# First pair's adaptive gain and shift moved from a DRAM broadcast consumed by the Pool engine to a TensorE row broadcast consumed by VectorE during setup

A Trainium2 kernel in raw Bass, reviewed for correctness before it was run.

## The reference

~~~python
import numpy as np
import jax
import jax.numpy as jnp
def _softmax(x, axis=-1):
    return jax.nn.softmax(x, axis=axis)
def _gelu(x):
    return jax.nn.gelu(x, approximate=True)
def _silu(x):
    return jax.nn.silu(x)
def _sigmoid(x):
    return jax.nn.sigmoid(x)
def _layernorm(x, axis=-1, eps=1e-05):
    m = jnp.mean(x, axis=axis, keepdims=True)
    v = jnp.var(x, axis=axis, keepdims=True)
    return (x - m) / jnp.sqrt(v + eps)
def _scatter_add(tgt, idx, src, axis=0):
    return tgt.at[idx].add(src)
def _segment_sum(src, seg, n):
    return jax.ops.segment_sum(src, seg, n)
kernel_name = 'mk_cond_seq_d1_seqx_r2_598c37'
def setup_inputs(seed: int=0):
    np.random.seed(seed)
    _w = jnp.asarray
    def _rec_inputs():
        import jax
        import jax.numpy as jnp
        _rk = jax.random.key(seed)
        x = -0.0005207 + 1.001 * jax.random.normal(jax.random.fold_in(_rk, 1), (64, 128, 512), jnp.float32)
        _lenS = 128 - jax.random.randint(jax.random.fold_in(_rk, 7), (64,), 0, max(1, 128 // 4) + 1, jnp.int32)
        _lenS2 = 128 - jax.random.randint(jax.random.fold_in(_rk, 8), (64,), 0, max(1, 128 // 4) + 1, jnp.int32)
        itok_B_34_63 = jax.random.randint(jax.random.fold_in(_rk, 12), (64,), 34, 64, jnp.int32)
        fside_Bx16xSxS_0 = -1.47943e-05 + 1.00017 * jax.random.normal(jax.random.fold_in(_rk, 13), (64, 16, 128, 128), jnp.float32)
        _validS = jnp.arange(128)[None, :] < _lenS[:, None]
        _validS2 = jnp.arange(128)[None, :] < _lenS2[:, None]
        _causal = jnp.tril(jnp.ones((128, 128), dtype=bool))
        mask_Bx1xSxS_bk0 = jnp.logical_not(jnp.broadcast_to(_validS[:, None, None, :], (64, 1, 128, 128)))
        return (x, itok_B_34_63, fside_Bx16xSxS_0, mask_Bx1xSxS_bk0)
    x, itok_B_34_63, fside_Bx16xSxS_0, mask_Bx1xSxS_bk0 = _rec_inputs()
    def _L0_cond_setup():
        import jax, jax.numpy as jnp
        import numpy as np
        import math
        D_MODEL = 512
        N_HEAD = 16
        HEAD_DIM = D_MODEL // N_HEAD
        D_FF = 2048
        NUM_STEPS = 100.0
        RESCALE = 4000.0
        EPS = 1e-05
        def _sin_emb(t):
            half = D_MODEL // 2
            x = t.astype(jnp.float32) / NUM_STEPS * RESCALE
            freqs = jnp.exp(jnp.arange(half, dtype=jnp.float32) * (-math.log(10000.0) / (half - 1)))
            e = x[:, None] * freqs[None, :]
            return jnp.concatenate([jnp.sin(e), jnp.cos(e)], axis=-1)
        def _ln(x):
            m = jnp.mean(x, axis=-1, keepdims=True)
            v = jnp.var(x, axis=-1, keepdims=True)
            return (x - m) / jnp.sqrt(v + EPS)
        def _gelu2(x):
            return x * jax.nn.sigmoid(1.702 * x)
        key = jax.random.key(seed)
        ks = jax.random.split(key, 24)
        B, S, D, F = (4, 256, D_MODEL, D_FF)
        std = 0.02
        inp = {'src': jax.random.normal(ks[0], (B, S, D), dtype=jnp.float32), 'src_mask': jax.random.randint(ks[1], (B, 1, S, S), 0, 2).astype(bool), 'timestep': jax.random.randint(ks[2], (B,), 0, 100, dtype=jnp.int32), 'attention_bias': jax.random.normal(ks[3], (B, N_HEAD, S, S), dtype=jnp.float32), 'W_ada': jax.random.normal(ks[4], (D, 2 * D), dtype=jnp.float32) * std, 'b_ada': jnp.zeros((2 * D,), dtype=jnp.float32), 'Wq': jax.random.normal(ks[5], (D, D), dtype=jnp.float32) * std, 'bq': jnp.zeros((D,), dtype=jnp.float32), 'Wk': jax.random.normal(ks[6], (D, D), dtype=jnp.float32) * std, 'bk': jnp.zeros((D,), dtype=jnp.float32), 'Wv': jax.random.normal(ks[7], (D, D), dtype=jnp.float32) * std, 'bv': jnp.zeros((D,), dtype=jnp.float32), 'Wo': jax.random.normal(ks[8], (D, D), dtype=jnp.float32) * std, 'bo': jnp.zeros((D,), dtype=jnp.float32), 'W1': jax.random.normal(ks[9], (D, F), dtype=jnp.float32) * std, 'b1': jnp.zeros((F,), dtype=jnp.float32), 'W2': jax.random.normal(ks[10], (F, D), dtype=jnp.float32) * std, 'b2': jnp.zeros((D,), dtype=jnp.float32), 'g2': jnp.ones((D,), dtype=jnp.float32), 'beta2': jnp.zeros((D,), dtype=jnp.float32)}
        return inp
    _L0_cond_all = _L0_cond_setup()
    _L0_cond_in = {k: v for k, v in _L0_cond_all.items() if k in ('W_ada', 'b_ada', 'Wq', 'bq', 'Wk', 'bk', 'Wv', 'bv', 'Wo', 'bo', 'W1', 'b1', 'W2', 'b2', 'g2', 'beta2')}
    del _L0_cond_all
    return {'x': x, 'itok_B_34_63': itok_B_34_63, 'fside_Bx16xSxS_0': fside_Bx16xSxS_0, 'mask_Bx1xSxS_bk0': mask_Bx1xSxS_bk0, 'L0_cond_W_ada': _L0_cond_in['W_ada'], 'L0_cond_b_ada': _L0_cond_in['b_ada'], 'L0_cond_Wq': _L0_cond_in['Wq'], 'L0_cond_bq': _L0_cond_in['bq'], 'L0_cond_Wk': _L0_cond_in['Wk'], 'L0_cond_bk': _L0_cond_in['bk'], 'L0_cond_Wv': _L0_cond_in['Wv'], 'L0_cond_bv': _L0_cond_in['bv'], 'L0_cond_Wo': _L0_cond_in['Wo'], 'L0_cond_bo': _L0_cond_in['bo'], 'L0_cond_W1': _L0_cond_in['W1'], 'L0_cond_b1': _L0_cond_in['b1'], 'L0_cond_W2': _L0_cond_in['W2'], 'L0_cond_b2': _L0_cond_in['b2'], 'L0_cond_g2': _L0_cond_in['g2'], 'L0_cond_beta2': _L0_cond_in['beta2']}
def reference(x, itok_B_34_63, fside_Bx16xSxS_0, mask_Bx1xSxS_bk0, L0_cond_W_ada, L0_cond_b_ada, L0_cond_Wq, L0_cond_bq, L0_cond_Wk, L0_cond_bk, L0_cond_Wv, L0_cond_bv, L0_cond_Wo, L0_cond_bo, L0_cond_W1, L0_cond_b1, L0_cond_W2, L0_cond_b2, L0_cond_g2, L0_cond_beta2):
    import jax
    import jax.numpy as jnp
    def _L0_cond_ref(src, src_mask, timestep, attention_bias, W_ada, b_ada, Wq, bq, Wk, bk, Wv, bv, Wo, bo, W1, b1, W2, b2, g2, beta2):
        import jax, jax.numpy as jnp
        import numpy as np
        import math
        D_MODEL = 512
        N_HEAD = 16
        HEAD_DIM = D_MODEL // N_HEAD
        D_FF = 2048
        NUM_STEPS = 100.0
        RESCALE = 4000.0
        EPS = 1e-05
        def _sin_emb(t):
            half = D_MODEL // 2
            x = t.astype(jnp.float32) / NUM_STEPS * RESCALE
            freqs = jnp.exp(jnp.arange(half, dtype=jnp.float32) * (-math.log(10000.0) / (half - 1)))
            e = x[:, None] * freqs[None, :]
            return jnp.concatenate([jnp.sin(e), jnp.cos(e)], axis=-1)
        def _ln(x):
            m = jnp.mean(x, axis=-1, keepdims=True)
            v = jnp.var(x, axis=-1, keepdims=True)
            return (x - m) / jnp.sqrt(v + EPS)
        def _gelu2(x):
            return x * jax.nn.sigmoid(1.702 * x)
        B, S, D = src.shape
        emb = jax.nn.silu(_sin_emb(timestep)) @ W_ada + b_ada
        scale, shift = jnp.split(emb[:, None, :], 2, axis=-1)
        x = _ln(src) * (1.0 + scale) + shift
        q = (x @ Wq + bq).reshape(B, S, N_HEAD, HEAD_DIM).transpose(0, 2, 1, 3)
        k = (x @ Wk + bk).reshape(B, S, N_HEAD, HEAD_DIM).transpose(0, 2, 1, 3)
        v = (x @ Wv + bv).reshape(B, S, N_HEAD, HEAD_DIM).transpose(0, 2, 1, 3)
        scores = jnp.einsum('bhqd,bhkd->bhqk', q / math.sqrt(HEAD_DIM), k)
        scores = scores + attention_bias
        scores = jnp.where(src_mask, -jnp.inf, scores.astype(jnp.float32))
        probs = jax.nn.softmax(scores, axis=-1).astype(v.dtype)
        ctx = jnp.einsum('bhqk,bhkd->bhqd', probs, v)
        ctx = ctx.transpose(0, 2, 1, 3).reshape(B, S, D)
        x = x + (ctx @ Wo + bo)
        h = _ln(x) * g2 + beta2
        ff = _gelu2(h @ W1 + b1) @ W2 + b2
        return x + ff
    x = _L0_cond_ref(x, mask_Bx1xSxS_bk0, itok_B_34_63, fside_Bx16xSxS_0, L0_cond_W_ada, L0_cond_b_ada, L0_cond_Wq, L0_cond_bq, L0_cond_Wk, L0_cond_bk, L0_cond_Wv, L0_cond_bv, L0_cond_Wo, L0_cond_bo, L0_cond_W1, L0_cond_b1, L0_cond_W2, L0_cond_b2, L0_cond_g2, L0_cond_beta2)
    return x
_drawn_inputs = setup_inputs
def setup_inputs(seed=0):
    import zlib
    import numpy as np
    out = dict(_drawn_inputs(seed))
    spreads = {'L0_cond_b_ada': (0.0, 0.1),
     'L0_cond_bq': (0.0, 0.8),
     'L0_cond_bk': (0.0, 0.8),
     'L0_cond_bv': (0.0, 0.1),
     'L0_cond_bo': (0.0, 0.1),
     'L0_cond_b1': (0.0, 0.1),
     'L0_cond_b2': (0.0, 0.1),
     'L0_cond_g2': (1.0, 0.2),
     'L0_cond_beta2': (0.0, 0.36)}
    factors = {'L0_cond_Wq': 8.0, 'L0_cond_Wk': 8.0}
    for name, (base, spread) in spreads.items():
        noise = np.random.default_rng([zlib.crc32(name.encode()), seed]).standard_normal(out[name].shape)
        drawn = base * np.exp(spread * noise) if base else spread * noise
        out[name] = jnp.asarray(drawn.astype(out[name].dtype))
    for name, factor in factors.items():
        out[name] = (out[name] * factor).astype(out[name].dtype)
    return out
~~~

## The kernel before

This version passed the check below.

Parts that the change does not touch are left out, as marked.

~~~python
import math
from collections import namedtuple
from contextlib import ExitStack
import numpy as np
import concourse.bass as bass
from concourse import mybir
F32 = mybir.dt.float32
F32R = mybir.dt.float32r
I32 = mybir.dt.int32
U8 = mybir.dt.uint8
ACT = mybir.ActivationFunctionType
ALU = mybir.AluOpType
P = 128
EPS = 1e-5
NUM_STEPS, RESCALE = 100.0, 4000.0
LOWEST = -3.0e38
ROUND = 1.5 * 2.0**23
TWO_PI = 2.0 * math.pi
PI_A = 6.28125
PI_B = float(np.float32(np.round((TWO_PI - PI_A) * 2**20) / 2**20))
PI_C = TWO_PI - PI_A - PI_B
DMA = 16
# ... lines 23 to 26 left out
def variance(dve, st, part, mean, ve, stats_ok, done, var_ready, n, rows):
# ... lines 28 to 33 left out
    dve.tensor_tensor(part[:, 3, :], part[:, 0, :], part[:, 0, :], ALU.mult)
    dve.tensor_scalar(mean, part[:, 2, :], 0.5, None, ALU.mult).then_inc(done, 1)
    at_least(dve, done, n * 3 + 2)
    dve.scalar_tensor_tensor(out=part[:, 0, :], in0=part[:, 3, :], scalar=half / 2.0, in1=part[:, 1, :],
                             op0=ALU.mult, op1=ALU.add).then_inc(done, 1)
    at_least(dve, done, n * 3 + 3)
    dve.tensor_scalar(ve, part[:, 0, :], 1.0 / rows, EPS, ALU.mult, ALU.add).then_inc(var_ready, 1)
def split(dve, hi, lo, of, hi_sem, done, n):
    dve.tensor_copy(hi, of).then_inc(hi_sem, 1)
    at_least(dve, hi_sem, n + 1)
    dve.tensor_tensor(lo, of, hi.bitcast(F32), ALU.subtract).then_inc(done, 1)
class FirstNorm:
    def __init__(self, nc, ctx, hold, x, ident, psX):
        sb = lambda name, shape, dt=F32: ctx.enter_context(nc.sbuf_tensor(name, shape, dt))
        sem = lambda name: hold.enter_context(nc.semaphore(name))
        B, _, DM = x.shape
        self.DM, self.CH, self.ident, self.psX = DM, DM // P, ident, psX
        self.rows = x.rearrange("b s n -> s b n")
        self.xin, self.xn = sb("xin", [P, 2, 2, DM]), sb("xn", [P, 2, DM])
        self.xres, self.adab = sb("xres", [P, 4, 2, DM]), sb("adab", [P, 2, 2 * DM])
        self.st, self.part = sb("st", [P, 2, 6]), sb("part", [P, 4, 2])
        self.mean, self.ve, self.rstd, self.expo = sb("mean", [P, 2]), sb("ve", [P, 2]), sb("rstd", [P, 2]), sb("expo", [P, 2])
        self.xT = [[sb(f"xT{u}_{n}", [P, self.CH, 2 * P], F32R) for n in ("hi", "lo")] for u in range(2)]
        self.x_in = [sem(f"x_in{u}") for u in range(2)]
        self.bn_done, self.part_done, self.var_ready, self.rstd_ready, self.xn_ready = (
            sem("bn_done"), sem("part_done"), sem("var_ready"), sem("rstd_ready"), sem("xn_ready"))
        self.adab_in = [sem(f"adab_in{b}") for b in range(2)]
        self.res_half, self.res_ready = sem("res_half"), sem("res_ready")
        self.xt_done, self.x_hi, self.x_split = sem("xt_done"), sem("x_hi"), sem("x_split")
        self.w_low = {n: sem(f"w{n}_low") for n in "vkq"}
        self.offsets_ready = sem("offsets_ready")
    def load(self, sp, q, u):
        at_least(sp, self.xn_ready, (q - 1) * 2)
        sp.dma_start(self.xin[:, u, :, :], self.rows[:, bass.ds(q * 2, 2), :]).then_inc(self.x_in[u], DMA)
    def load_gains(self, sp, ada_rows, q, b):
        at_least(sp, self.res_ready, (q - 1) * 2 + (b + 1))
        sp.dma_start(self.adab[:, b, :], ada_rows[bass.ds(q * 2 + b, 1), :].to_broadcast([P, 2 * self.DM])).then_inc(self.adab_in[b], DMA)
    def statistics(self, dve, q, u):
        at_least(dve, self.x_in[u], ((q - u) // 2 + 1) * DMA)
        for b in range(2):
            dve.bn_stats(self.st[:, b, :], self.xin[:, u, b, :]).then_inc(self.bn_done, 1)
    def spread(self, dve, q):
        at_least(dve, self.xn_ready, q * 2)
        at_least(dve, self.rstd_ready, q)
        variance(dve, self.st, self.part, self.mean[:, :], self.ve[:, :], (self.bn_done, q * 2 + 2),
                 self.part_done, self.var_ready, q, self.DM)
    def root(self, pool, q):
        at_least(pool, self.var_ready, q + 1)
        pool.tensor_tensor(self.rstd[:, :], self.ve[:, :], self.expo[:, :], ALU.pow).then_inc(self.rstd_ready, 1)
    def normalize(self, dve, q, u, b):
        at_least(dve, self.rstd_ready, q + 1)
        at_least(dve, self.res_half, q * 2 + (b - 1))
        dve.tensor_scalar(self.xn[:, b, :], self.xin[:, u, b, :], self.mean[:, b:b + 1], self.rstd[:, b:b + 1],
                          ALU.subtract, ALU.mult).then_inc(self.xn_ready, 1)
    def residual(self, pool, q, slot, b):
        out = self.xres[:, slot, b, :]
        at_least(pool, self.xn_ready, q * 2 + (b + 1))
        at_least(pool, self.adab_in[b], (q + 1) * DMA)
        pool.tensor_tensor(out, self.xn[:, b, :], self.adab[:, b, 0:self.DM], ALU.mult).then_inc(self.res_half, 1)
        at_least(pool, self.res_half, q * 2 + (b + 1))
        pool.tensor_tensor(out, out, self.adab[:, b, self.DM:], ALU.add).then_inc(self.res_ready, 1)
    def transpose(self, pe, q, slot, b):
        at_least(pe, self.res_ready, q * 2 + (b + 1))
        at_least(pe, self.x_split, q * 2 + b)
        for c in range(self.CH):
            last = pe.transpose(self.psX[:, c, :], self.xres[:, slot, b, c * P:(c + 1) * P], self.ident[:, :])
        last.then_inc(self.xt_done, 1)
    def high(self, act, q, u, b):
        at_least(act, self.xt_done, q * 2 + (b + 1))
        act.activation(self.xT[u][0][:, :, b * P:(b + 1) * P], self.psX[:, :, :], ACT.Copy).then_inc(self.x_hi, 1)
    def low(self, dve, q, u, b):
# ... lines 105 to 108 left out
A_TYPE = ((4, 0, ALU.add, 3), (5, 4, ALU.subtract, 1), (6, 1, ALU.subtract, 0), (7, 2, ALU.subtract, 5))
B_TYPE = ((4, 0, ALU.subtract, 1), (5, 3, ALU.subtract, 4), (6, 3, ALU.subtract, 0), (7, 2, ALU.subtract, 5))
FACTOR = {1: (0, 0), 2: (1, 1), 3: (6, 2), 4: (2, 6), 5: (3, 3), 6: (4, 4), 7: (5, 5)}
RAW, COMBINED = slice(0, 3), slice(3, 7)
# ... lines 113 to 126 left out
class SecondNorm:
    def __init__(self, nc, ctx, hold, resid, ident, psX, NB, FF, r0, r, hTf, T):
        sb = lambda name, shape, dt=F32: ctx.enter_context(nc.sbuf_tensor(name, shape, dt))
        sem = lambda name: hold.enter_context(nc.semaphore(name))
        DM = resid.shape[2]
# ... lines 132 to 143 left out
    def of(self, n):
        return self.r0 if isinstance(n, int) and n == 0 else self.r
    def load(self, sp, n):
        if not isinstance(n, int) or n > 1:
            at_least(sp, self.xt_done, n * 4)
# ... lines 149 to 157 left out
    def root(self, pool, n):
        at_least(pool, self.var_ready, n + 1)
        at_least(pool, self.hn_ready, n * self.NB)
        pool.tensor_tensor(self.rstd[:, :], self.ve[:, :], self.expo[:, :], ALU.pow).then_inc(self.rstd_ready, 1)
    def normalize(self, dve, n, b):
        at_least(dve, self.rstd_ready, n + 1)
        dve.tensor_scalar(self.of(n)[:, b, :], self.of(n)[:, b, :], self.mean[:, b:b + 1], self.rstd[:, b:b + 1],
                          ALU.subtract, ALU.mult).then_inc(self.hn_ready, 1)
    def early(self, n):
        return isinstance(n, int) and n == 0
# ... lines 168 to 202 left out
class Weights:
    AT = (3, 4, 5, 6, 7, 1, 0, 2)
    def __init__(self, nc, hold, d, raw, wc, units, stage, factors):
        sem = lambda name: hold.enter_context(nc.semaphore(name))
# ... lines 207 to 213 left out
        self.f_part, self.f_sums, self.f_out = sem("factor_part"), sem("factor_sums"), sem("factor_out")
    def fetch(self, sp, m, kind, seq, turn):
        if not (isinstance(seq, int) and seq == 0):
            sp.wait_ge(self.f_out, seq * DMA)
        t, done, at = self.stage[:, :, :], self.stage_in[kind], bass.ds(m, 1)
        if kind == 0:
            for q, (a, b) in enumerate(((1, 0), (0, 0), (0, 1), (1, 1))):
                sp.dma_start(t[:, q, :].rearrange("p (c f) -> p c f", c=2).unsqueeze(1), self.rows1[:, b, a, at, :, :]).then_inc(done, DMA)
        else:
            sp.dma_start(t[:, 0, :].unsqueeze(1), self.rows2[:, 0, at, 1, :]).then_inc(done, DMA)
            sp.dma_start(t[:, 1, :].unsqueeze(1), self.rows2[:, 0, at, 0, :]).then_inc(done, DMA)
            sp.dma_start(t[:, 2:4, :].unsqueeze(1), self.rows2[:, 1, at, :, :]).then_inc(done, DMA)
    def sums(self, pool, kind, seq, turn, parts):
        pool.wait_ge(self.stage_in[kind], (turn + 1) * ((4, 3)[kind] * DMA))
        combine(pool, slot(slots(self.stage)), (A_TYPE, B_TYPE)[kind], self.f_part, seq, self.f_sums, parts)
    def keep(self, sp, seq):
        sp.wait_ge(self.f_sums, seq + 1)
        sp.dma_start(self.factors[:, bass.ds(seq, 1), :], self.stage[:, 1:8, :].rearrange("p q n -> p (q n)").unsqueeze(1)).then_inc(self.f_out, DMA)
    def kept(self, m):
        j = m % self.units
# ... lines 234 to 236 left out
    def arrived(self, m):
        return (2 if m in (6, 7) else 1) * 2 * DMA if m < self.units else ((m - self.units) // 2 + 1) * 2 * DMA
    def load(self, sp, m):
        if m in (6, 7):
            sp.wait_ge(self.w_ready, 2 * ((1, 4)[m - 6] + 1))
# ... lines 242 to 258 left out
def setup_part(nc, block, hold, d, w, norm, ada_rows, bq_s, bk_c, bv_bc, raw_o, wo_in):
    B, DM = d["x"].shape[0], d["x"].shape[2]
    HALF, CH, HD = DM // 2, DM // P, DM // 16
    assert 2 * B == P
    ident = norm.ident
    with ExitStack() as ctx:
        sb = lambda name, shape, dt=F32: ctx.enter_context(nc.sbuf_tensor(name, shape, dt))
        sem = lambda name: hold.enter_context(nc.semaphore(name))
# ... lines 267 to 269 left out
        psB = [ctx.enter_context(nc.psum_tensor(f"psB{i}", [P, DM], F32)) for i in range(2)]
        shift_ok, bo_ok, shares_done, share_used = sem("shift_ok"), sem("bo_ok"), sem("shares_done"), sem("share_used")
        raw = [sb(f"raw_{n}", [P, CH, DM]) for n in names]
        split_w = [w["qkvo".index(n)] for n in names]
        w_ada = sb("w_ada", [P, CH, 2 * DM])
        b_ada = sb("b_ada", [B, 2 * DM])
        bq_raw = sb("bq_raw", [P, CH])
        t_int = sb("t_int", [P, 1], I32)
        col = sb("col", [P, 8])
        quarter = sb("quarter", [P, 2])
        q_hi = sb("q_hi", [P, 1], F32R)
        freqs, angle, turns, rest = (sb(n, [P, HALF]) for n in ("freqs", "angle", "turns", "rest"))
        emb, expm, gate = (sb(n, [P, HALF]) for n in ("emb", "expm", "gate"))
        embT = sb("embT", [P, 2, CH // 2, B])
        ada = sb("ada", [B, 2 * DM])
        psT = ctx.enter_context(nc.psum_tensor("psT", [P, CH // 2, 2 * B], F32))
        psA = ctx.enter_context(nc.psum_tensor("psA", [B, 2, DM], F32))
        small_in, ada_in, bias_in, w_in = sem("small_in"), sem("ada_in"), sem("row_bias_in"), [sem(f"w_in{i}") for i in range(3)]
        ident_ok, gate_ok, sin_ok, exp_ok = sem("ident_ok"), sem("gate_ok"), sem("sin_ok"), sem("exp_ok")
        quarter_ok, rest_ok, chain, gate_turned, embT_ok, ada_done, ada_ok, rows_out, w_hi = (
            sem("quarter_ok"), sem("rest_ok"), sem("chain"), sem("gate_turned"), sem("embT_ok"), sem("ada_done"),
            sem("ada_ok"), sem("rows_out"), sem("w_hi"))
        def by_slot(t, c):
            return t[:, c, :].rearrange("p (i a d) -> p a i d", i=4, a=4)
        def in_slots(t, c):
            return t[:, c, :].rearrange("p (a i d) -> p a i d", i=4, a=4)
        def low(eng, i, chunks):
            eng.wait_ge(w_hi, i + 1)
            for c in chunks:
                if names[i] == "v":
                    last = eng.tensor_tensor(split_w[i][1][:, c, :], raw[i][:, c, :], split_w[i][0][:, c, :].bitcast(F32), ALU.subtract)
                else:
                    last = eng.tensor_tensor(in_slots(split_w[i][1], c), by_slot(raw[i], c),
                                             in_slots(split_w[i][0], c).bitcast(F32), ALU.subtract)
            last.then_inc(norm.w_low[names[i]], 1)
        @block.sync
        def _(sp):
            for half in (slice(0, B), slice(B, 2 * B)):
                sp.dma_start(t_int[half, :], d["t"].rearrange("(b a) -> b a", a=1)).then_inc(small_in, DMA)
            sp.dma_start(freqs[:, :], d["freqs"].rearrange("(a f) -> a f", a=1).to_broadcast([P, HALF])).then_inc(small_in, DMA)
            norm.load(sp, 0, 0)
            sp.dma_start(w_ada[:, :, :], d["W_ada"].rearrange("(c p) n -> p c n", p=P)).then_inc(ada_in, DMA)
            with nc.allow_non_contiguous_dma(reason="bias columns"):
                for t, name in ((bq_raw, "bq"), (bk_c, "bk")):
                    for i in range(4):
                        sp.dma_start(t[i * HD:(i + 1) * HD, :], d[name][i * P:(i + 1) * P].rearrange("(a d) -> d a", a=4)).then_inc(bias_in, DMA)
                sp.dma_start(bo_col[:, :], d["bo"].rearrange("(c p) -> p c", p=P)).then_inc(bias_in, DMA)
            for i, n in enumerate(names):
                sp.dma_start(raw[i][:, :, :], d["W" + n].rearrange("(c p) n -> p c n", p=P)).then_inc(w_in[i], DMA)
                if i == 0:
                    sp.dma_start(b_ada[:, :], d["b_ada"].rearrange("(a f) -> a f", a=1).to_broadcast([B, 2 * DM])).then_inc(bias_in, DMA)
                    sp.dma_start(bv_bc[:, :], d["bv"].rearrange("(a f) -> a f", a=1).to_broadcast([P, DM])).then_inc(bias_in, DMA)
                    sp.dma_start(bo_row[:, :], d["bo"].rearrange("(a f) -> a f", a=1).to_broadcast([B, DM])).then_inc(bias_in, DMA)
            sp.dma_start(raw_o[:, :, :], d["Wo"].rearrange("(c p) n -> p c n", p=P)).then_inc(wo_in, DMA)
            sp.wait_ge(ada_ok, 2)
            sp.dma_start(ada_rows, ada[:, :]).then_inc(rows_out, DMA)
            sp.wait_ge(rows_out, DMA)
            for b in range(2):
                norm.load_gains(sp, ada_rows, 0, b)
            norm.load(sp, 1, 1)
        @block.gpsimd
        def _(pool):
            for a in range(2):
                for c, unit in enumerate((1.0, TWO_PI)):
                    pool.memset(quarter[a * B:(a + 1) * B, c:c + 1], 0.25 * unit * a).then_inc(quarter_ok, 1)
            pool.wait_ge(quarter_ok, 4)
            pool.memset(norm.expo[:, :], -0.5).then_inc(quarter_ok, 1)
            pool.memset(ident[:, :], 0.0).then_inc(ident_ok, 1)
            pool.wait_ge(ident_ok, 1)
            pool.affine_select(out=ident[:, :], in_=ident[:, :], compare_op=ALU.not_equal, fill=1.0,
                               base=0, pattern=[[-1, P]], channel_multiplier=1).then_inc(ident_ok, 1)
            pool.wait_ge(quarter_ok, 5)
            norm.root(pool, 0)
            pool.wait_ge(bias_in, 12 * DMA)
            pool.tensor_copy(bo_rep[:, :, :], bo_col[:, :].unsqueeze(2).to_broadcast([P, CH, P])).then_inc(bo_ok, 1)
            pool.tensor_tensor(b_ada[:, DM:], b_ada[:, DM:], bo_row[:, :], ALU.add).then_inc(shift_ok, 1)
            low(pool, 2, range(CH // 2, CH))
        @block.scalar
        def _(act):
            def high(i):
                act.wait_ge(w_in[i], DMA)
# ... lines 351 to 363 left out
        def _(pe):
            pe.wait_ge(ident_ok, 2)
            pe.wait_ge(gate_ok, 1)
            for c in range(CH // 2):
                last = pe.transpose(psT[:, c, :], gate[:, c * P:(c + 1) * P], ident[:, :])
            last.then_inc(gate_turned, 1)
            pe.wait_ge(embT_ok, 1)
            pe.wait_ge(ada_in, DMA)
            for h in range(2):
                for c in range(CH):
                    last = pe.matmul(psA[:, h, :], embT[:, c // 2, c % 2, :], w_ada[:, c, h * DM:(h + 1) * DM],
                                     start=(c == 0), stop=(c == CH - 1))
                last.then_inc(ada_done, 1)
            pe.wait_ge(bo_ok, 1)
            for i in range(3):
                pe.wait_ge(w_in[i], DMA)
                if i == 2:
                    pe.wait_ge(share_used, 1)
                for c in range(CH):
                    last = pe.matmul(psB[i % 2][:, :], bo_rep[:, c, :], raw[i][:, c, :], start=(c == 0), stop=(c == CH - 1))
                last.then_inc(shares_done, 1)
        @block.vector
        def _(dve):
# ... lines 387 to 410 left out
            then(dve.scalar_tensor_tensor(out=r, in0=k, scalar=-PI_B, in1=r, op0=ALU.mult, op1=ALU.add))
            then(dve.scalar_tensor_tensor(out=r, in0=k, scalar=-PI_C, in1=r, op0=ALU.mult, op1=ALU.add))
            then(dve.tensor_scalar(r, r, quarter[:, 1:2], None, ALU.add))
            dve.tensor_scalar(r, r, 3.1415925, -3.1415925, ALU.min, ALU.max).then_inc(rest_ok, 1)
            norm.statistics(dve, 0, 0)
            norm.spread(dve, 0)
            dve.wait_ge(exp_ok, 1)
            then(dve.tensor_scalar(expm[:, :], expm[:, :], 1.0, None, ALU.add))
            then(dve.reciprocal(expm[:, :], expm[:, :]))
            dve.tensor_tensor(gate[:, :], emb[:, :], expm[:, :], ALU.mult).then_inc(gate_ok, 1)
            norm.normalize(dve, 0, 0, 0)
            dve.wait_ge(gate_turned, 1)
            dve.tensor_copy(embT[:, :, :, :], psT[:, :, :].rearrange("p c (a b) -> p a c b", a=2)).then_inc(embT_ok, 1)
            low(dve, 0, range(CH))
            dve.wait_ge(bias_in, 12 * DMA)
            dve.wait_ge(ada_done, 1)
            dve.scalar_tensor_tensor(out=ada[:, 0:DM], in0=psA[:, 0, :], scalar=1.0, in1=b_ada[:, 0:DM],
                                     op0=ALU.add, op1=ALU.add).then_inc(ada_ok, 1)
            dve.wait_ge(ada_done, 2)
            dve.wait_ge(shift_ok, 1)
            dve.tensor_tensor(ada[:, DM:], psA[:, 1, :], b_ada[:, DM:], ALU.add).then_inc(ada_ok, 1)
            low(dve, 1, range(CH))
            dve.wait_ge(shares_done, 1)
            dve.scalar_tensor_tensor(out=bv_bc[:, :], in0=psB[0][:, :], scalar=-1.0, in1=bv_bc[:, :],
                                     op0=ALU.mult, op1=ALU.add).then_inc(share_used, 1)
            low(dve, 2, range(CH // 2))
            def share_of(i, bias):
                dve.wait_ge(shares_done, i + 1)
                then(dve.tensor_tensor(pick[:, :, :].rearrange("p a (i d) -> p a i d", i=4), psB[i % 2][:, :].rearrange("p (i a d) -> p a i d", i=4, a=4),
                                       ident[:, :].rearrange("p (i d) -> p i d", i=4).unsqueeze(1).to_broadcast([P, 4, 4, HD]), ALU.mult))
                then(dve.tensor_reduce(share[:, i - 1, :], pick[:, :, :], mybir.AxisListType.X, ALU.add))
                then(dve.tensor_tensor(bias, bias, share[:, i - 1, :], ALU.subtract))
            share_of(1, bk_c[:, :])
            share_of(2, bq_raw[:, :])
            dve.tensor_scalar(bq_s[:, :], bq_raw[:, :], HD ** -0.5, None, ALU.mult).then_inc(norm.offsets_ready, 1)
Half = namedtuple("Half", "attn prev done mask bias proj value turn gains stats load norm tail last split_o first_o begin end unit")
def half(p, b, pairs):
    t, batches = p * 2 + b, pairs * 2
    batch, pair = (lambda m: 0 <= m < batches), (lambda q: 0 <= q < pairs)
    return Half(attn=batch(t), prev=batch(t - 1), done=batch(t - 2), mask=batch(t + 1), bias=batch(t + 2), proj=pair(p + 1),
                value=0 if p == pairs - 1 else 2 if pair(p + 1) and p != pairs - 2 else None,
                turn=pair(p + 2), gains=pair(p + 3), stats=b == 0 and pair(p + 3), load=b == 0 and pair(p + 4), norm=batch(t + 5),
                tail=p == pairs - 1, last=t == batches, split_o=t == -1, first_o=t == 1, begin=t if t < 0 else None, end=t - batches if p >= pairs - 4 else None, unit=None)
def steady(b, unit=None):
    return Half(attn=True, prev=True, done=True, mask=True, bias=True, proj=True, value=2, turn=True, gains=True, stats=b == 0, load=b == 0,
                norm=True, tail=False, last=False, split_o=False, first_o=False, begin=None, end=None, unit=unit)
def attention_part(nc, block, hold, d, w, norm, ada_rows, resid, psD, bq_s, bk_c, bv_bc, raw_o, wo_in, second, weights):
    B, S, DM = d["x"].shape
    H = d["bias"].shape[1]
    HD, CH = DM // H, DM // P
    HG = P // HD
    G = H // HG
    PAIRS, UNROLL, units = B // 2, 4, weights.units
    wq, wk, wv, wo = w
    with ExitStack() as ctx:
        sb = lambda name, shape, dt=F32: ctx.enter_context(nc.sbuf_tensor(name, shape, dt))
        sem = lambda name: hold.enter_context(nc.semaphore(name))
        kf, qf = sb("kf", [P, 2, G, 2 * P]), sb("qf", [P, 2, G, 2 * P])
        v = sb("v", [P, 2, 2, DM])
        bias = sb("bias", [P, 2, H, S])
        mask = sb("mask", [P, 2, S], U8)
        mneg = sb("mneg", [P, 2, S])
        s = sb("s", [P, 2, H, S])
# ... lines 474 to 478 left out
        psS = [ctx.enter_context(nc.psum_tensor(f"psS{i}", [P, HG, S], F32)) for i in range(G)]
        psC = ctx.enter_context(nc.psum_tensor("psC", [P, G, P], F32))
# ... lines 481 to 505 left out
                    step(p, p % UNROLL, b, half(p, b, PAIRS))
        def normalize_p(eng, t, b, g, done=prob_ready):
            heads = slice(HG * g, HG * g + HG)
            at_least(eng, rinv_ready, t * G + (g + 1))
            eng.tensor_tensor(s[:, b, heads, :], s[:, b, heads, :],
                               rinv[:, b, heads].unsqueeze(2).to_broadcast([P, HG, S]), ALU.mult).then_inc(done, 1)
        @block.sync
        def _(sp):
            def load_bias(t, q, b):
                at_least(sp, score_ready, (t - 1) * G)
                for heads in (slice(0, H // 2), slice(H // 2, H)):
                    sp.dma_start(bias[:, b, heads, :], bias_rows[:, bass.ds(t, 1), heads, :]).then_inc(bias_in[b], DMA)
                sp.dma_start(mask[:, b, :], mask_rows[:, bass.ds(t, 1), :]).then_inc(mask_in[b], DMA)
            def store(t, b):
                at_least(sp, r_ready, t + 1)
                sp.dma_start(r_rows[:, bass.ds(t, 1), :], rout[:, b, :]).then_inc(r_out[b], DMA)
            def load_first_group():
                for b in range(2):
                    sp.wait_ge(r_out[b], second.NB // 2 * DMA)
                sp.wait_ge(wo_split, 1)
                second.load(sp, 0)
                with nc.allow_non_contiguous_dma(reason="columns of gains and offsets"):
                    for t, name in ((second.g2_c, "g2"), (second.be_c, "beta2"), (second.b1_c, "b1")):
                        sp.dma_start(t[:, :], d[name].rearrange("(c p) -> p c", p=P)).then_inc(second.cols_in, DMA)
            def step(p, u, b, on):
# ... lines 531 to 554 left out
                if on.end == -4:
                    sp.wait_ge(norm.res_ready, B)
                    weights.load(sp, 0)
                if on.end == -2:
# ... lines 559 to 562 left out
                if on.end == 0:
                    for m in (2, 3):
                        sp.wait_ge(second.t_ready, 2 * (m - 1))
                        weights.load(sp, m)
                if on.end == 1:
                    for m in (4, 5):
                        weights.load(sp, m)
            run(sp, step)
        @block.gpsimd
        def _(pool):
            def add_mask(q, b, g):
                at_least(pool, bias_in[b], (q + 1) * (2 * DMA))
                at_least(pool, neg_ready[b], q + 1)
                heads = slice(HG * g, HG * g + HG)
                pool.tensor_tensor(bias[:, b, heads, :], bias[:, b, heads, :],
                                   mneg[:, b, :].unsqueeze(1).to_broadcast([P, HG, S]), ALU.add).then_inc(bias_ready[b], 1)
            def step(p, u, b, on):
                t = p * 2 + b
                if on.turn:
                    norm.residual(pool, p + 2, (u + 2) % UNROLL, b)
                if on.prev and not on.last:
                    normalize_p(pool, t - 1, 1 - b, G - 1)
                if on.end in (-2, -1):
                    second.sums(pool, 0, on.end + 2)
                if on.mask:
                    for g in range(G - 1):
                        add_mask(p + b, 1 - b, g)
                if on.attn:
                    normalize_p(pool, t, b, 0)
                if on.mask:
                    add_mask(p + b, 1 - b, G - 1)
                if on.attn and on.end != -1:
                    normalize_p(pool, t, b, 1)
                if on.stats:
                    norm.root(pool, p + 3)
                if on.attn:
# ... lines 599 to 611 left out
        def _(act):
            def copy_k(q, u, a):
                at_least(act, k_done, q * G + (a + 1))
                at_least(act, qk_done, (q - 1) * 2)
                act.activation(kf[:, u, a, :], psD[1 - a % 2][:, 0:2 * P], ACT.Identity, bias=bk_c[:, a:a + 1]).then_inc(k_copied, 1)
            def copy_q(q, u, a):
                at_least(act, q_done, q * G + (a + 1))
# ... lines 619 to 630 left out
            def step(p, u, b, on):
# ... lines 632 to 672 left out
                if on.end == 0:
                    act.wait_ge(v_done, B)
                    for piece in range(2):
                        second.high(act, 0, 0, 1, piece)
                        weights.high(act, 0, piece)
            act.wait_ge(norm.offsets_ready, 1)
            run(act, step)
        @block.vector
        def _(dve):
# ... lines 682 to 685 left out
            def scores(t, p, b, g):
# ... lines 687 to 689 left out
                at_least(dve, pt_done, (t - 2) * G + (g + 1))
                dve.tensor_tensor(s[:, b, heads, :], psS[g][:, :, :], bias[:, b, heads, :], ALU.add).then_inc(score_ready, 1)
            def highest(t, b, g):
                heads = slice(HG * g, HG * g + HG)
                at_least(dve, score_ready, t * G + (g + 1))
                dve.tensor_reduce(nmx[:, b, heads], s[:, b, heads, :], mybir.AxisListType.X, ALU.max,
                                  negate=True).then_inc(nmax_ready, 1)
            def invert(t, b, g):
                heads = slice(HG * g, HG * g + HG)
                at_least(dve, exp_done, t * G + (g + 1))
                dve.reciprocal(rinv[:, b, heads], sums[:, b, heads]).then_inc(rinv_ready, 1)
            def negate_mask(q, b):
                at_least(dve, mask_in[b], (q + 1) * DMA)
                at_least(dve, bias_ready[b], q * G)
                dve.tensor_scalar(mneg[:, b, :], mask[:, b, :], LOWEST, None, ALU.mult).then_inc(neg_ready[b], 1)
            def context(t):
                at_least(dve, pv_done, t + 1)
                at_least(dve, o_done, t)
                split(dve, cT[0][:, :, :], cT[1][:, :, :], psC[:, :, :], ctx_hi, ctx_split, t)
            def add_residual(t, q, slot, b):
                at_least(dve, o_done, t + 1)
                at_least(dve, r_out[b], q * DMA)
                dve.tensor_tensor(rout[:, b, :], psD[0][:, :], norm.xres[:, slot, b, :], ALU.add).then_inc(r_ready, 1)
            def first_half(p, u, b, on):
                t = p * 2 + b
# ... lines 715 to 735 left out
                else:
# ... lines 737 to 741 left out
                    if on.mask:
                        negate_mask(p + b, 1 - b)
                    if on.attn:
                        scores(t, p, b, 2)
                        highest(t, b, 0)
                    if on.prev:
                        invert(t - 1, 1 - b, G - 1)
                    if on.attn:
                        scores(t, p, b, 3)
                        for g in range(1, G):
                            highest(t, b, g)
            def second_half(p, u, b, on):
                t = p * 2 + b
                if on.norm:
                    if b:
                        norm.normalize(dve, p + 3, (u + 3) % 2, 0)
                    else:
                        norm.normalize(dve, p + 2, u % 2, 1)
                if on.stats:
                    norm.statistics(dve, p + 3, (u + 3) % 2)
                if on.attn:
                    invert(t, b, 0)
                if on.stats:
                    norm.spread(dve, p + 3)
                if on.prev:
                    context(t - 1)
                if on.attn:
                    invert(t, b, 1)
                if on.end == -1:
                    normalize_p(dve, t, b, 1, prob_dve)
                if on.turn:
                    norm.low(dve, p + 2, u % 2, b)
                if on.begin == -2:
                    dve.wait_ge(norm.w_low["q"], 2)
                if on.value == 2:
                    add_bv(t + 2, (u + 1) % 2, b)
# ... lines 778 to 819 left out
        def _(pe):
# ... lines 821 to 878 left out
            def step(p, u, b, on):
# ... lines 880 to 882 left out
                if on.begin is not None and on.proj:
                    pe.wait_ge(norm.w_low["q" if b else "k"], 2 if b else 1)
                if on.proj:
                    at_least(pe, v_ready, t + 2 if on.value is not None else B - 2)
# ... lines 887 to 917 left out
                if on.begin == -2:
                    pe.wait_ge(norm.w_low["v"], 1)
                if on.value == 2:
                    at_least(pe, copied, q * G + 3)
# ... lines 922 to 944 left out
def feed_part(nc, block, hold, d, norm, weights, places, resid, gated, psX, out):
    B, S, DM = d["x"].shape
    NB, J, wc, T, b1_c, ident = norm.NB, weights.units, weights.wc, norm.T, norm.b1_c, norm.ident
    GROUPS = B // NB
    LAST, K, H = GROUPS - 1, GROUPS * J, 2 * P
    with ExitStack() as ctx:
        sem = lambda name: hold.enter_context(nc.semaphore(name))
# ... lines 952 to 954 left out
        bank = lambda name: ctx.enter_context(nc.psum_tensor(name, [P, 512], F32))
# ... lines 956 to 973 left out
        UP_ORDER = (1, 6, 7, 5, 2, 4, 3)
        ACC_ORDER = (1, 2, 4, 6, 7, 5, 3)
        DRAIN_ORDER, COPY_ORDER = (1, 6, 7, 5, 3), (2, 4)
# ... lines 977 to 995 left out
        def fixed(n):
            return isinstance(n, int)
        def after(k, i=None):
            return k * 7 + (7 if i is None else UP_ORDER.index(i) + 1)
        def turns_at(first):
# ... lines 1001 to 1018 left out
        def _(sp):
            def store_g(k, s):
                at_least(sp, g_sums, k + 1)
                sp.dma_start(gated_units[:, bass.ds(k, 1), 0:4 * H], gu[:, s, :, :].rearrange("p q n -> p (q n)").unsqueeze(1)).then_inc(g_out[s], DMA)
                sp.dma_start(gated_units[:, bass.ds(k, 1), 4 * H:], s1p[:, s % 2, :].unsqueeze(1)).then_inc(g_out[s], DMA)
            def load_g(k, s):
                t = columns(k, s)
                sp.dma_start(t[:, 6, :].unsqueeze(1), gated_units[:, bass.ds(k, 1), 0:H]).then_inc(g_in[s], DMA)
                sp.dma_start(t[:, 1:5, :].rearrange("p q n -> p (q n)").unsqueeze(1), gated_units[:, bass.ds(k, 1), H:]).then_inc(g_in[s], DMA)
            def load_rd(n, u):
                at_least(sp, y_out[u], (n - u) // 2 * (2 * DMA))
# ... lines 1030 to 1063 left out
            def down(n, j, u, first):
# ... lines 1065 to 1071 left out
                if first and j == 1:
                    sp.wait_ge(s_ready, 4)
                    sp.dma_start(b2_bc[:, :], d["b2"].rearrange("(a f) -> a f", a=1).to_broadcast([P, DM])).then_inc(b2_in, DMA)
                if first and j in (1, 3):
                    weights.load(sp, J + (6 if j == 1 else 7))
# ... lines 1077 to 1165 left out
        def _(act):
# ... lines 1167 to 1174 left out
            def gate_first(k, j, s):
                at_least(act, c11_ready, k + 1)
                at_least(act, c12_ready, k + 1)
                act.activation(gu[:, s, 0:2, :], gu[:, s, 0:2, :], ACT.Gelu_apprx_sigmoid, bias=b1_c[:, j:j + 1]).then_inc(g1_done, 1)
            def gate_second(k, j, s):
                at_least(act, c21_ready, k + 1)
                act.activation(gu[:, s, 2:4, :], gu[:, s, 2:4, :], ACT.Gelu_apprx_sigmoid,
                               bias=b1_c[:, J + j:J + j + 1]).then_inc(g2_done, 1)
            def up(n, j, u, first):
                k, begun = n * J + j, not (first and j == 0)
# ... lines 1185 to 1432 left out
def layer(nc, d, out):
    B, S, DM = d["x"].shape
    CH, H = DM // P, d["bias"].shape[1]
    assert S == P and DM == 4 * P and H == 16 and B % 4 == 0
    resid = nc.dram_tensor("resid", [B, S, DM], F32, kind="Internal").ap()
    ada_rows = nc.dram_tensor("ada_rows", [B, 2 * DM], F32, kind="Internal").ap()
    factors = nc.dram_tensor("factors", [16, P, 14 * P], F32, kind="Internal").ap()
    gated = nc.dram_tensor("gated", [B // 4, 8, P, 10 * P], F32, kind="Internal").ap()
    with ExitStack() as hold, nc.Block() as block, ExitStack() as whole:
        shared = lambda name, shape, dt=F32: whole.enter_context(nc.sbuf_tensor(name, shape, dt))
        ident = shared("ident", [P, P])
        def at_once(*tensors):
            with ExitStack() as used:
                return [used.enter_context(nc.sbuf_tensor(name, shape, dt)) for name, shape, dt in tensors]
# ... lines 1447 to 1456 left out
        turn = [whole.enter_context(nc.psum_tensor(f"turn{i}", [P, CH, P], F32)) for i in range(2)]
# ... lines 1458 to 1472 left out
        with ExitStack() as ctx:
            sb = lambda name, shape, dt=F32: ctx.enter_context(nc.sbuf_tensor(name, shape, dt))
            bq_s, bk_c, bv_bc = sb("bq_s", [P, CH]), sb("bk_c", [P, CH]), sb("bv_bc", [P, DM])
            wo_in = hold.enter_context(nc.semaphore("wo_in"))
            psD = [ctx.enter_context(nc.psum_tensor("psD0", [P, DM], F32)), turn[1][:, :, :].rearrange("p c k -> p (c k)")]
# ... lines 1478 to 1487 left out
_INS = {"x": "x", "t": "itok_B_34_63", "bias": "fside_Bx16xSxS_0", "mask": "mask_Bx1xSxS_bk0"} | {
    n: f"L0_cond_{n}" for n in ("W_ada", "b_ada", "Wq", "bq", "Wk", "bk", "Wv", "bv", "Wo", "bo",
                                "W1", "b1", "W2", "b2", "g2", "beta2")}
def kernel(**inputs):
# ... lines 1492 to 1500 left out
    for name, a in arrays.items():
        d[name[3:]] = nc.dram_tensor(name, a.shape, mybir.dt.from_np(a.dtype), kind="ExternalInput").ap()
    out = nc.dram_tensor("out", arrays["in_x"].shape, F32, kind="ExternalOutput").ap()
# ... lines 1504 to 1507 left out
~~~

## The change

The first pair of batches no longer waits for its gain and shift rows to go out to DRAM and return as a broadcast. TensorE multiplies a one-hot selector by the `ada` rows still in SBUF, so each row appears on all 128 partitions of `psA`, and VectorE applies it directly in `first_residual`. The gain buffers then start with pair 1, so their counts shift by one pair. New waits at the first bias load replace the ordering that the old path gave the DMA queue.

~~~diff
--- before.py
+++ after.py
@@ -65,9 +65,10 @@
     def load(self, sp, q, u):
         at_least(sp, self.xn_ready, (q - 1) * 2)
         sp.dma_start(self.xin[:, u, :, :], self.rows[:, bass.ds(q * 2, 2), :]).then_inc(self.x_in[u], DMA)
     def load_gains(self, sp, ada_rows, q, b):
-        at_least(sp, self.res_ready, (q - 1) * 2 + (b + 1))
+        if not (isinstance(q, int) and q == 1):
+            at_least(sp, self.res_ready, (q - 1) * 2 + (b + 1))
         sp.dma_start(self.adab[:, b, :], ada_rows[bass.ds(q * 2 + b, 1), :].to_broadcast([P, 2 * self.DM])).then_inc(self.adab_in[b], DMA)
     def statistics(self, dve, q, u):
         at_least(dve, self.x_in[u], ((q - u) // 2 + 1) * DMA)
         for b in range(2):
@@ -87,12 +88,18 @@
                           ALU.subtract, ALU.mult).then_inc(self.xn_ready, 1)
     def residual(self, pool, q, slot, b):
         out = self.xres[:, slot, b, :]
         at_least(pool, self.xn_ready, q * 2 + (b + 1))
-        at_least(pool, self.adab_in[b], (q + 1) * DMA)
+        at_least(pool, self.adab_in[b], q * DMA)
         pool.tensor_tensor(out, self.xn[:, b, :], self.adab[:, b, 0:self.DM], ALU.mult).then_inc(self.res_half, 1)
         at_least(pool, self.res_half, q * 2 + (b + 1))
         pool.tensor_tensor(out, out, self.adab[:, b, self.DM:], ALU.add).then_inc(self.res_ready, 1)
+    def first_residual(self, dve, b, gains, gains_ready):
+        out = self.xres[:, 0, b, :]
+        dve.wait_ge(gains_ready, b + 1)
+        dve.tensor_tensor(out, self.xn[:, b, :], gains[:, 0, :], ALU.mult).then_inc(self.res_half, 1)
+        dve.wait_ge(self.res_half, b + 1)
+        dve.tensor_tensor(out, out, gains[:, 1, :], ALU.add).then_inc(self.res_ready, 1)
     def transpose(self, pe, q, slot, b):
         at_least(pe, self.res_ready, q * 2 + (b + 1))
         at_least(pe, self.x_split, q * 2 + b)
         for c in range(self.CH):
@@ -282,9 +289,11 @@
         emb, expm, gate = (sb(n, [P, HALF]) for n in ("emb", "expm", "gate"))
         embT = sb("embT", [P, 2, CH // 2, B])
         ada = sb("ada", [B, 2 * DM])
         psT = ctx.enter_context(nc.psum_tensor("psT", [P, CH // 2, 2 * B], F32))
-        psA = ctx.enter_context(nc.psum_tensor("psA", [B, 2, DM], F32))
+        psA = ctx.enter_context(nc.psum_tensor("psA", [P, 2, DM], F32))
+        pair_rows = sb("pair_rows", [B, 2, P])
+        rows_ok, gains_ready = sem("pair_rows_ok"), sem("gains_ready")
         small_in, ada_in, bias_in, w_in = sem("small_in"), sem("ada_in"), sem("row_bias_in"), [sem(f"w_in{i}") for i in range(3)]
         ident_ok, gate_ok, sin_ok, exp_ok = sem("ident_ok"), sem("gate_ok"), sem("sin_ok"), sem("exp_ok")
         quarter_ok, rest_ok, chain, gate_turned, embT_ok, ada_done, ada_ok, rows_out, w_hi = (
             sem("quarter_ok"), sem("rest_ok"), sem("chain"), sem("gate_turned"), sem("embT_ok"), sem("ada_done"),
@@ -323,10 +332,8 @@
             sp.dma_start(raw_o[:, :, :], d["Wo"].rearrange("(c p) n -> p c n", p=P)).then_inc(wo_in, DMA)
             sp.wait_ge(ada_ok, 2)
             sp.dma_start(ada_rows, ada[:, :]).then_inc(rows_out, DMA)
             sp.wait_ge(rows_out, DMA)
-            for b in range(2):
-                norm.load_gains(sp, ada_rows, 0, b)
             norm.load(sp, 1, 1)
         @block.gpsimd
         def _(pool):
             for a in range(2):
@@ -337,8 +344,10 @@
             pool.memset(ident[:, :], 0.0).then_inc(ident_ok, 1)
             pool.wait_ge(ident_ok, 1)
             pool.affine_select(out=ident[:, :], in_=ident[:, :], compare_op=ALU.not_equal, fill=1.0,
                                base=0, pattern=[[-1, P]], channel_multiplier=1).then_inc(ident_ok, 1)
+            pool.wait_ge(ident_ok, 2)
+            pool.tensor_copy(pair_rows[:, :, :], ident[0:B, 0:2].unsqueeze(2).to_broadcast([B, 2, P])).then_inc(rows_ok, 1)
             pool.wait_ge(quarter_ok, 5)
             norm.root(pool, 0)
             pool.wait_ge(bias_in, 12 * DMA)
             pool.tensor_copy(bo_rep[:, :, :], bo_col[:, :].unsqueeze(2).to_broadcast([P, CH, P])).then_inc(bo_ok, 1)
@@ -370,11 +379,20 @@
             pe.wait_ge(embT_ok, 1)
             pe.wait_ge(ada_in, DMA)
             for h in range(2):
                 for c in range(CH):
-                    last = pe.matmul(psA[:, h, :], embT[:, c // 2, c % 2, :], w_ada[:, c, h * DM:(h + 1) * DM],
+                    last = pe.matmul(psA[0:B, h, :], embT[:, c // 2, c % 2, :], w_ada[:, c, h * DM:(h + 1) * DM],
                                      start=(c == 0), stop=(c == CH - 1))
                 last.then_inc(ada_done, 1)
+            def gains(b):
+                for h in range(2):
+                    last = pe.matmul(psA[:, h, :], pair_rows[:, b, :], ada[:, h * DM:(h + 1) * DM], start=True, stop=True)
+                last.then_inc(gains_ready, 1)
+            pe.wait_ge(rows_ok, 1)
+            pe.wait_ge(ada_ok, 2)
+            gains(0)
+            pe.wait_ge(norm.res_ready, 1)
+            gains(1)
             pe.wait_ge(bo_ok, 1)
             for i in range(3):
                 pe.wait_ge(w_in[i], DMA)
                 if i == 2:
@@ -423,14 +441,17 @@
             dve.tensor_copy(embT[:, :, :, :], psT[:, :, :].rearrange("p c (a b) -> p a c b", a=2)).then_inc(embT_ok, 1)
             low(dve, 0, range(CH))
             dve.wait_ge(bias_in, 12 * DMA)
             dve.wait_ge(ada_done, 1)
-            dve.scalar_tensor_tensor(out=ada[:, 0:DM], in0=psA[:, 0, :], scalar=1.0, in1=b_ada[:, 0:DM],
+            dve.scalar_tensor_tensor(out=ada[:, 0:DM], in0=psA[0:B, 0, :], scalar=1.0, in1=b_ada[:, 0:DM],
                                      op0=ALU.add, op1=ALU.add).then_inc(ada_ok, 1)
             dve.wait_ge(ada_done, 2)
             dve.wait_ge(shift_ok, 1)
-            dve.tensor_tensor(ada[:, DM:], psA[:, 1, :], b_ada[:, DM:], ALU.add).then_inc(ada_ok, 1)
+            dve.tensor_tensor(ada[:, DM:], psA[0:B, 1, :], b_ada[:, DM:], ALU.add).then_inc(ada_ok, 1)
+            norm.normalize(dve, 0, 0, 1)
+            norm.first_residual(dve, 0, psA, gains_ready)
             low(dve, 1, range(CH))
+            norm.first_residual(dve, 1, psA, gains_ready)
             dve.wait_ge(shares_done, 1)
             dve.scalar_tensor_tensor(out=bv_bc[:, :], in0=psB[0][:, :], scalar=-1.0, in1=bv_bc[:, :],
                                      op0=ALU.mult, op1=ALU.add).then_inc(share_used, 1)
             low(dve, 2, range(CH // 2))
@@ -442,19 +463,19 @@
                 then(dve.tensor_tensor(bias, bias, share[:, i - 1, :], ALU.subtract))
             share_of(1, bk_c[:, :])
             share_of(2, bq_raw[:, :])
             dve.tensor_scalar(bq_s[:, :], bq_raw[:, :], HD ** -0.5, None, ALU.mult).then_inc(norm.offsets_ready, 1)
-Half = namedtuple("Half", "attn prev done mask bias proj value turn gains stats load norm tail last split_o first_o begin end unit")
+Half = namedtuple("Half", "attn prev done mask bias proj value turn gains stats load norm tail last split_o first_o begin end unit opening")
 def half(p, b, pairs):
     t, batches = p * 2 + b, pairs * 2
     batch, pair = (lambda m: 0 <= m < batches), (lambda q: 0 <= q < pairs)
     return Half(attn=batch(t), prev=batch(t - 1), done=batch(t - 2), mask=batch(t + 1), bias=batch(t + 2), proj=pair(p + 1),
                 value=0 if p == pairs - 1 else 2 if pair(p + 1) and p != pairs - 2 else None,
                 turn=pair(p + 2), gains=pair(p + 3), stats=b == 0 and pair(p + 3), load=b == 0 and pair(p + 4), norm=batch(t + 5),
-                tail=p == pairs - 1, last=t == batches, split_o=t == -1, first_o=t == 1, begin=t if t < 0 else None, end=t - batches if p >= pairs - 4 else None, unit=None)
+                tail=p == pairs - 1, last=t == batches, split_o=t == -1, first_o=t == 1, begin=t if t < 0 else None, end=t - batches if p >= pairs - 4 else None, unit=None, opening=p == -2)
 def steady(b, unit=None):
     return Half(attn=True, prev=True, done=True, mask=True, bias=True, proj=True, value=2, turn=True, gains=True, stats=b == 0, load=b == 0,
-                norm=True, tail=False, last=False, split_o=False, first_o=False, begin=None, end=None, unit=unit)
+                norm=True, tail=False, last=False, split_o=False, first_o=False, begin=None, end=None, unit=unit, opening=False)
 def attention_part(nc, block, hold, d, w, norm, ada_rows, resid, psD, bq_s, bk_c, bv_bc, raw_o, wo_in, second, weights):
     B, S, DM = d["x"].shape
     H = d["bias"].shape[1]
     HD, CH = DM // H, DM // P
@@ -511,8 +532,11 @@
                                rinv[:, b, heads].unsqueeze(2).to_broadcast([P, HG, S]), ALU.mult).then_inc(done, 1)
         @block.sync
         def _(sp):
             def load_bias(t, q, b):
+                if isinstance(t, int) and t == 0:
+                    sp.wait_ge(norm.offsets_ready, 1)
+                    sp.wait_ge(norm.w_low["q"], 2)
                 at_least(sp, score_ready, (t - 1) * G)
                 for heads in (slice(0, H // 2), slice(H // 2, H)):
                     sp.dma_start(bias[:, b, heads, :], bias_rows[:, bass.ds(t, 1), heads, :]).then_inc(bias_in[b], DMA)
                 sp.dma_start(mask[:, b, :], mask_rows[:, bass.ds(t, 1), :]).then_inc(mask_in[b], DMA)
@@ -577,9 +601,9 @@
                 pool.tensor_tensor(bias[:, b, heads, :], bias[:, b, heads, :],
                                    mneg[:, b, :].unsqueeze(1).to_broadcast([P, HG, S]), ALU.add).then_inc(bias_ready[b], 1)
             def step(p, u, b, on):
                 t = p * 2 + b
-                if on.turn:
+                if on.turn and not on.opening:
                     norm.residual(pool, p + 2, (u + 2) % UNROLL, b)
                 if on.prev and not on.last:
                     normalize_p(pool, t - 1, 1 - b, G - 1)
                 if on.end in (-2, -1):
@@ -754,9 +778,9 @@
                 t = p * 2 + b
                 if on.norm:
                     if b:
                         norm.normalize(dve, p + 3, (u + 3) % 2, 0)
-                    else:
+                    elif not on.opening:
                         norm.normalize(dve, p + 2, u % 2, 1)
                 if on.stats:
                     norm.statistics(dve, p + 3, (u + 3) % 2)
                 if on.attn:
~~~

## The check

The check is the build for the chip, then a run in the instruction-level simulator with its race detector on. The run must end, and the outputs must be finite and agree with the reference within bounds. The ways it can end:

A. it passes
B. a data race: two accesses to the same memory (SBUF, PSUM or DRAM) that nothing orders, a PSUM bank conflict among them
C. a semaphore race: a wait that different increments can meet, or an increment or clear that is not ordered with a wait and can change what the wait sees
D. deadlock or hang: instructions wait on each other for ever, whether the build finds the cycle, the simulator stops, or the run times out
E. NaN or inf turns up in an output or on the way
F. wrong values: finite, but they differ from the reference by more than the check allows
G. a read of memory that was never written or still holds another tile's data, or an access out of bounds
H. the build refuses the kernel: no space, an operand or instruction that the hardware rules do not allow, or a check of the builder such as low-precision accumulation
I. the chip stops the program with an error

## The review, before the run

**Broadcast matmul.** `pair_rows[k, b, m]` is `ident[k, b]`, so `psA[:, h, :]` becomes row `b` of `ada` on every partition. K is 64, M is 128 and N is 512 fp32, which is one bank. Each matmul is its own group with `start=True`. Both `ada` halves are written before `ada_ok` reaches 2, and `rows_ok` covers the selector. The products are by one or zero, so numerics hold.

**`psA` reuse.**
- VectorE reads the `ada` sums from `psA[0:B, ...]`. PE overwrites them only after `pe.wait_ge(ada_ok, 2)`.
- `gains(1)` overwrites both banks after `pe.wait_ge(norm.res_ready, 1)`. That increment sits on the second operation of `first_residual(0)`, so both reads are done.
- Bytes per partition are unchanged by `[P, 2, DM]`, so the bank layout stays as it was.
- Attention banks that alias `psA` are written after the transpose of batch 1, which waits `res_ready >= 2`.

**`xn` on VectorE.** `first_residual` has no wait on `xn_ready`, so this needs a chain.
- For b=0, the normalize precedes the `embT` copy. `embT_ok` leads to PE, then `ada_done`, which VectorE waits on.
- For b=1, the normalize precedes the first multiply of `first_residual(0)`. VectorE waits for that multiply through `res_half >= 1`.
- Both rely on in-order completion, which `variance` already relies on when it reads `part[:, 3, :]`.
- The in-place add waits `res_half >= b + 1`.

**Counts.**
- `res_half` and `res_ready` receive two increments from VectorE, then Pool's. Pool's first residual is pair 1 and waits `xn_ready >= 3`. VectorE posts that after `first_residual(1)`, so the two sources are ordered.
- Pool's self-wait for pair 1, b=0 is 3 = 2 + 1. The total of `res_ready` stays B, as `sp.wait_ge(norm.res_ready, B)` expects.
- `adab_in[b]` is 16 after pair 1, matching `q * DMA`. Pair 1 is the first writer of `adab`, so dropping its wait is sound. Pair 2 waits for `res_ready` 3 and 4.
- `opening` (p = -2) skips exactly `residual(0, b)` and `normalize(0, ., 1)`. The slot is (2 + 2) % 4 = 0, the one `first_residual` writes.

**Setup memory reused by attention.** This deserves the least trust. Pool's `residual(0)` formerly placed its whole setup program before PE and SP continued.
- Bias and mask loads now wait for `offsets_ready` and `w_low["q"] >= 2`. These cover VectorE's last setup operation and Pool's last read of `raw[2]`.
- ACT waits `offsets_ready` before attention. It does not itself cover Pool's `low(pool, 2, ...)`, so `kf` needs checking by address.
- `kf`, `qf` and `v` are the first 8 + 8 + 8 KiB of attention. The upper half of `raw[2]` starts about 26 KiB into setup, so it falls under `bias` or later, assuming both phases allocate from the same base.
- `qf` also follows PE's wait on `w_low["q"] >= 2`, and `v` follows VectorE's own wait.
- The DMA read of `ada` is closed by `rows_out`. The pair-1 load is issued after it, and VectorE waits on that load through `x_in[1]`.

**Deadlock.** PE `gains(0)` needs Pool's early copy and `ada_ok`. VectorE then gives `res_ready`, PE gives `gains_ready` 2, and the shares follow. Pool's `shift_ok` depends only on earlier work. SP's new waits need only setup work whose DMAs it has already issued. No cycle appears.

**Operands and space.** Each VectorE operation has one PSUM input, and partitions start at 0. The Pool broadcast copy has the form already used for `bo_rep`. `pair_rows` adds 1 KiB at the end of setup. Setup comes to about 63 KiB by estimate, and attention appears larger.

The PSUM page of the Trainium skill allows VectorE to read PSUM directly and limits a matmul to one bank. Both are respected.

A 88%, B 5%, C 2%, D 1%, E 0.5%, F 1%, G 1%, H 1%, I 0.5%.

Forecast: A

## The result

The version passed the check.

## An earlier try

An earlier version of this change failed with a data race:

~~~text
RaceCondition: Single-core race (core 0)
WRITE(bias) without proper synchronization with prior op READ(raw_q) which is Activation instruction #8, but this WRITE is only synchronized with Activation instructions through #3. The current op is SDMA packets on HWDGE queue of SP (qSPDynamicHW) engines 0,1,2,3,4,5,6,7,8,9,10,11,12,13,14,15 (#26 on engine 0).
Prior Instruction I-115 : ACT Activation wait:S[w_in2]>=16 out=[dt.float32r@wq_hi_set:[[2048, 128], [1, 512]]] in=[dt.float32@raw_q_set:[[2048, 128], [32, 4], [128, 4], [1, 32]], 0, 1, 0] func=ActivationFunctionType.Copy 
Current Instruction I-272 :  SP DMACopy out=[dt.float32@bias_set:[[4096, 128], [128, 8], [1, 128]]] in=[dt.float32@in_bias_set:[[128, 128], [16384, 8], [1, 128]]] queue=qSPDynamicHW mode=Copy oob_is_err=True cce_op=AluOpType.bypass single_packet=False ant_dge_precooked=True  update:S[bias_in0]+=16
~~~

From that version to this one:

~~~diff
--- before.py
+++ after.py
@@ -527,18 +527,21 @@
                     step(p, p % UNROLL, b, half(p, b, PAIRS))
         def normalize_p(eng, t, b, g, done=prob_ready):
             heads = slice(HG * g, HG * g + HG)
             at_least(eng, rinv_ready, t * G + (g + 1))
             eng.tensor_tensor(s[:, b, heads, :], s[:, b, heads, :],
                                rinv[:, b, heads].unsqueeze(2).to_broadcast([P, HG, S]), ALU.mult).then_inc(done, 1)
         @block.sync
         def _(sp):
             def load_bias(t, q, b):
+                if isinstance(t, int) and t == 0:
+                    sp.wait_ge(norm.offsets_ready, 1)
+                    sp.wait_ge(norm.w_low["q"], 2)
                 at_least(sp, score_ready, (t - 1) * G)
                 for heads in (slice(0, H // 2), slice(H // 2, H)):
                     sp.dma_start(bias[:, b, heads, :], bias_rows[:, bass.ds(t, 1), heads, :]).then_inc(bias_in[b], DMA)
                 sp.dma_start(mask[:, b, :], mask_rows[:, bass.ds(t, 1), :]).then_inc(mask_in[b], DMA)
             def store(t, b):
                 at_least(sp, r_ready, t + 1)
                 sp.dma_start(r_rows[:, bass.ds(t, 1), :], rout[:, b, :]).then_inc(r_out[b], DMA)
             def load_first_group():
                 for b in range(2):
~~~

## Which parts matter

Each of these was run through the same check:

- the change without its part at lines 327 to 377 (from `for b in range(2):`) of the kernel before: was refused by the build ("AssertionError: matmul output partition dimension mismatch: expected 64 (lhsT free dimension), but got 128 /   line 1519, in kernel: layer(nc, d, out) /   line 1500, in layer: setup_part(nc, block, hold, d, w, first, ada_rows, bq_s, bk_c, bv_bc, raw_o, wo_in)")
- the change without its part at lines 427 to 433 (from `dve.scalar_tensor_tensor(out=ada[:, 0:DM], in0=psA[:, 0, :], scalar=1.`) of the kernel before: was refused by the build ("AssertionError: scalar_tensor_tensor partition size mismatch: AP[0] has 64 partitions, AP[1] has 128 partitions /   line 1525, in kernel: layer(nc, d, out) /   line 1506, in layer: setup_part(nc, block, hold, d, w, first, ada_rows, bq_s, bk_c, bv_bc, raw_o, wo_in)")

## Why

**Setup memory reused by attention.** The earlier try decides this place. Without the two waits in `load_bias` it raced: the DMA write of `bias` against the ScalarE read of `raw_q`. So `bias` shares bytes with `raw_q`.

In the kernel before, `load_gains` for pair 1 waited on `res_ready`. Pool posted that in `residual(0, b)`, which follows `low(pool, 2, range(CH // 2, CH))` in its program. That `low` begins with `eng.wait_ge(w_hi, i + 1)`, so SP was placed behind ScalarE's split of `raw_q`.

The change moves the first residual to VectorE and drops that wait, so the side effect is gone. Keeping only the dropped wait would not by itself have restored it. `first_residual(1)` follows `low(dve, 1, ...)`, which waits for `w_hi` 2 and not 3 (not run).

The passing version waits explicitly before the first bias load:

- `sp.wait_ge(norm.w_low["q"], 2)` needs both halves of `low(…, 2, …)`, by VectorE and Pool. Each started after `w_hi` reached 3. This covers the ScalarE, VectorE and Pool reads of `raw_q`.
- `sp.wait_ge(norm.offsets_ready, 1)` comes after `share_of(2, bq_raw[:, :])`, which waits for `shares_done` 3. This covers the PE read of `raw[2]` and VectorE's setup work before it.

**`psA` used three times.** PE overwrites the `ada` sums only after `pe.wait_ge(ada_ok, 2)`, when VectorE has read both halves. `gains(1)` overwrites row 0 only after `pe.wait_ge(norm.res_ready, 1)`, which sits on the second operation of `first_residual(0)`. Without that wait, PE could write the bank that VectorE is reading (not run).

**Partition counts.** `psA` now has 128 partitions, while the `ada` sums use `B` = 64. The two runs with a part left out point to the slices. Each left out other lines of the change as well, so it is the message that names the cause. Without the part that holds `psA[0:B, h, :]` in the matmul, the build stops with "expected 64 (lhsT free dimension), but got 128". Without the part that holds the VectorE slices it stops at the first of them with "scalar_tensor_tensor partition size mismatch".

**Counts of `adab_in`.** Pair 0 no longer loads gains, so each `adab_in[b]` is 16 after pair 1, and `at_least(pool, self.adab_in[b], q * DMA)` asks for 16.

With the old `(q + 1) * DMA`, Pool would stand at a wait for 32 in `residual(1, 0)`, ahead of the third increment of `res_ready`. SP would stand in `load_gains(2, 0)`, waiting for that third increment ahead of the DMA that brings 32. Each would wait for the other (not run).

**`res_half` and `res_ready` with two posting engines.** VectorE posts 1 and 2 of each. Pool's first residual waits for `xn_ready` 3, which VectorE posts after `first_residual(1)`. `on.opening` skips exactly the two Pool residuals and the one VectorE normalize that moved, so no increment is doubled.

**Reads of `xn` without a wait on `xn_ready`.** `normalize(dve, 0, 0, 1)` comes before the multiply of `first_residual(0)`, and VectorE waits for that multiply through `res_half` before it reads `xn[:, 1, :]`. The race detector accepted this.

**Not settled.** No run separates the two new waits in `load_bias`, so which of them the race needs alone is not shown. The left-out lines hide the `w_hi` increments, `at_least`, and allocations that fix the exact addresses. No timing is shown, so the gain in speed is open.

## On a chip

The pass leaves open how the chip behaves where `xn` is read on VectorE with no wait on the writing instruction. The VectorE performance page of the Trainium skill warns that a read right after a write on one engine can be stale, but measured that a semaphore or one intervening operation removes it. The code has intervening VectorE operations between the writer and the reader of each half, and a wait that depends on one of those later operations, not on the writer itself; no chip run is shown.

## The review in hindsight

The forecast was right. The deciding step was the section on setup memory reused by attention. It noted that Pool's `residual(0)` "formerly placed its whole setup program before PE and SP continued", looked for what had relied on that, and found the two new waits in `load_bias`. The earlier try confirms that this was the dangerous place, and that `bias` does overlap `raw_q`.

One gap is real. The review says that the waits "cover VectorE's last setup operation and Pool's last read of `raw[2]`". It does not follow the ScalarE read of `raw[2]`, which is the access the earlier try raced on, nor the PE read. Both are covered: `eng.wait_ge(w_hi, i + 1)` in `low` brings in ScalarE, and `dve.wait_ge(shares_done, i + 1)` brings in PE. A list of all four readers would have closed the point.

The `adab_in` and `res_ready` counts were worked out with real numbers and stand.

## What to carry to other kernels

When work moves from one engine to another or a wait is dropped, ask what else that wait ordered besides the buffer it names. Here a wait about gain rows also kept the first bias load behind ScalarE's reads of `raw_q`, and the earlier try without a replacement raced. For each buffer that takes over old memory, list every engine and DMA queue that read or wrote the old contents, and trace each one to a wait before the first write.
